# A change to a kernel

A Trainium2 kernel in raw Bass. Each change is traced through the code before it is run; then its result is given, and at the end why.

## The inputs

From the reference program:

~~~python
kernel_name = 'mk_flamingo_gated_d2_seqx_r8_1b9f37'
~~~

The reference program's inputs, by name, type and shape:

~~~text
x: float32 [16, 128, 256]
ctx_1024: float32 [16, 128, 128]
mask_BxS2_bf1: bool [16, 128]
g_xattn: float32 [2]
g_ffn: float32 [2]
L0_xattn_Wq: float32 [256, 2048]
L0_xattn_Wk: float32 [128, 2048]
L0_xattn_Wv: float32 [128, 2048]
L0_xattn_Wo: float32 [2048, 256]
L0_xattn_gq: float32 [128]
L0_xattn_gk: float32 [128]
L0_ffn_gate_W_packed: int32 [2048, 128]
L0_ffn_gate_scales: float32 [2048, 8]
L0_ffn_up_W_packed: int32 [2048, 128]
L0_ffn_up_scales: float32 [2048, 8]
L0_ffn_down_W_packed: int32 [256, 1024]
L0_ffn_down_scales: float32 [256, 64]
L1_xattn_Wq: float32 [256, 2048]
L1_xattn_Wk: float32 [128, 1024]
L1_xattn_Wv: float32 [128, 1024]
L1_xattn_Wo: float32 [2048, 256]
L1_ffn_W_router: float32 [8, 256]
L1_ffn_W_sgate: float32 [1, 256]
L1_ffn_Ws_gate_up: float32 [256, 1408]
L1_ffn_Ws_down: float32 [704, 256]
L1_ffn_We_gate_up: float32 [8, 256, 352]
L1_ffn_We_down: float32 [8, 176, 256]
~~~

## The kernel

This version passes the check below. Parts that the changes do not touch are left out, as marked.

~~~python
from contextlib import ExitStack
import concourse.bass as bass
from concourse import mybir
F32 = mybir.dt.float32
F32R = mybir.dt.float32r
I32 = mybir.dt.int32
U8 = mybir.dt.uint8
F8 = mybir.dt.float8e3
ALU = mybir.AluOpType
ACT = mybir.ActivationFunctionType
AX = mybir.AxisListType
P = 128
B = 16
D = 256
KD = D // P
H = 16
GB = 4
G = B // GB
N = GB * P
QH = 4
NQ = H // QH
EPS = 1e-5
MASKED = -float(2 ** 100)
SKV = 8
I_SH, I_MOE, E = 704, 176, 8
NF0 = 2048
def f32(ap):
    return ap.bitcast(F32)
class Core:
    def __init__(self, nc, ctx):
        self.nc, self.ctx = nc, ctx
        self.x = self.sb("x_sb", [P, B, D])
        self.ident = self.sb("ident", [P, P])
        self.gates = self.sb("gates", [P, 4])
        self.half = self.sb("half", [P, 16])
        self.bn, self.mv, self.rstd = self.sb("bn", [P, GB, 6]), self.sb("mv", [P, 7, GB]), self.sb("rstd", [P, GB])
        self.bank = [ctx.enter_context(nc.psum_tensor(f"bank{i}", [P, N], F32)) for i in range(8)]
        self.sems = []
        self.x_loaded = self.sem("x_loaded_first"), self.sem("x_loaded_rest")
    def sem(self, name):
        self.sems.append(self.nc.alloc_semaphore(name))
        return self.sems[-1]
    def recycle_semaphores(self, kept):
        self.nc.clear_and_free_semaphores([s for s in self.sems if s not in kept])
        self.sems = list(kept)
        self.nc.all_engine_barrier()
    def sb(self, name, shape, dt=F32):
        return self.ctx.enter_context(self.nc.sbuf_tensor(name, shape, dt))
    def two_views(self, name, shape, ctx):
        offset = (self.nc.sbuf_base + 31) // 32 * 32
        rounded = ctx.enter_context(self.nc.sbuf_tensor(f"{name}_lo", shape, F32R))
        return self.nc.alloc_sbuf_tensor_at(f"{name}_raw", shape, F32, offset=offset), rounded
def three_pass(nc, out, w, x, start, stop):
    nc.tensor.matmul(out, w[0], x[0], start=start, stop=False)
    nc.tensor.matmul(out, w[0], x[1], start=False, stop=False)
    return nc.tensor.matmul(out, w[1], x[0], start=False, stop=stop)
class TokenNorm:
    def __init__(self, nc, core, name, tiles=None):
        self.nc, self.core = nc, core
        self.bn, self.mv, self.rstd = tiles or (core.bn, core.mv, core.rstd)
        self.stats_ready, self.halves_ready, self.moments_ready, self.rstd_ready = self.sems = [
            core.sem(f"{n}_{name}") for n in ("stats_ready", "halves_ready", "moments_ready", "rstd_ready")]
    def statistics(self, dve, m):
        for b in range(GB):
            self.batch_statistics(m, b)
        self.moments(dve, m)
    def batch_statistics(self, m, b):
        self.nc.vector.bn_stats(self.bn[:, b, :], flat(self.core.x[:, bass.ds(m * GB + b, 1), :])).then_inc(self.stats_ready, 1)
# ... lines 69 to 81 left out
    def root(self, pool, m):
        pool.wait_ge(self.moments_ready, m + 1)
        self.nc.gpsimd.tensor_tensor(self.rstd[:, :], self.mv[:, 1, :], self.core.half[:, 0:GB], ALU.pow).then_inc(self.rstd_ready, 1)
    def normalise(self, dve, m, xn, ready):
        for b in range(GB):
            self.normalise_batch(dve, m, b, xn, ready)
    def normalise_batch(self, dve, m, b, xn, ready):
        if b == 0:
            dve.wait_ge(self.rstd_ready, m + 1)
        last = self.nc.vector.tensor_scalar(xn[:, b, :], flat(self.core.x[:, bass.ds(m * GB + b, 1), :]), self.mv[:, 0, b:b + 1],
                                            self.rstd[:, b:b + 1], ALU.subtract, ALU.mult)
        if b == GB - 1:
            last.then_inc(ready, 1)
def credit(name):
    return {"k_summed": 2, "pc_ready": 1, "out_read": 1}.get(name, 0)
def flat(ap):
    return ap.rearrange("p a b -> p (a b)")
class EarlyWeights:
    def __init__(self, nc, core, offset, a):
        def at(name, shape, first):
            return nc.alloc_sbuf_tensor_at(name, shape, F32, offset=offset + 4 * first)
        self.v, self.k, self.o = at("v_early", [P, SKV * P], 0), at("k_early", [P, SKV * P], SKV * P), at("o_early", [P, H, D], 2 * SKV * P)
        self.ctx = at("ctx_early", [P, B, P], 2 * SKV * P + H * D)
        self.loaded = {n: core.sem(f"{n}_early_loaded") for n in "vkoc"}
        self.a = a
    def load(self, sp):
        a = self.a
        sp.dma_start(self.v[:, :], a["L1_xattn_Wv"]).then_inc(self.loaded["v"], 16)
        sp.dma_start(self.k[:, :], a["L1_xattn_Wk"]).then_inc(self.loaded["k"], 16)
        sp.dma_start(self.ctx[:, :, :], a["ctx_1024"].rearrange("b s c -> s b c")).then_inc(self.loaded["c"], 16)
        sp.dma_start(self.o[:, :, :], a["L1_xattn_Wo"].rearrange("(h d) e -> d h e", d=P)).then_inc(self.loaded["o"], 16)
def prepare_attention(nc, core, layer, Wq, Wk, Wv, Wo, w, a, early, norm):
# ... lines 114 to 118 left out
    with ExitStack() as ctx:
        def sb(name, shape, dt=F32):
            return ctx.enter_context(nc.sbuf_tensor(f"{name}_p{layer}", shape, dt))
        def sem(name):
            return core.sem(f"{name}_p{layer}")
# ... lines 124 to 147 left out
        def is_product(n):
            return units[n][0] in ("vo", "m")
        def before(n):
            return sum(is_product(k) == is_product(n) for k in range(n))
        with nc.Block() as block:
# ... lines 153 to 173 left out
            if layer == 0:
                @block.gpsimd
                def _(pool):
                    nc.gpsimd.memset(core.ident[:, :], 0.0).then_inc(zeroed, 1)
                    nc.gpsimd.memset(core.half[:, :], -0.5).then_inc(made, 1)
                    pool.wait_ge(zeroed, 1)
                    nc.gpsimd.affine_select(out=core.ident[:, :], in_=core.ident[:, :], compare_op=ALU.not_equal,
                                            fill=1.0, base=0, pattern=[[-1, P]], channel_multiplier=1).then_inc(ident_made, 1)
                    pool.wait_ge(made, 1)
                    pool.wait_ge(raw_hi, 2)
                    nc.gpsimd.tensor_tensor(w["q"][1][:, 1, :], q_raw[:, 1, :], f32(w["q"][0][:, 1, :]), ALU.subtract)
            else:
                @block.gpsimd
                def _(pool):
                    norm.root(pool, 0)
# ... lines 189 to 227 left out
            def target(kind, i, part):
                if kind == "vo":
                    return flat(w["vo"][part][:, 2 * i:2 * i + 2, :])
                return w["q"][part].rearrange("p k (h c) -> p h k c", c=P)[:, 2 * i:2 * i + 2, :, :]
            def bank_view(n, kind):
                return core.bank[n % 8][:, :].rearrange("p (h k c) -> p h k c", h=2, k=KD) if kind == "m" else core.bank[n % 8][:, :]
# ... lines 234 to 258 left out
            def _(dve):
# ... lines 260 to 268 left out
                for n, (kind, i) in enumerate(units):
# ... lines 270 to 275 left out
                    nc.vector.tensor_tensor(target(kind, i, 1), bank_view(n, kind), f32(target(kind, i, 0)),
                                            ALU.subtract).then_inc(split_done, 1)
                if layer == 0:
                    dve.wait_ge(raw_hi, KD + 1)
# ... lines 280 to 308 left out
    def heads(names, i, k):
        group, j = divmod(k + i // GB - 1, NQ)
        if k + i // GB < G * NQ:
            order.extend((group, name, i % GB, j + 1) for name in names.split())
    def project(i, k):
        group, j = divmod(k - 1, NQ)
        if k < G * NQ:
            order.extend((group, name, i, j) for name in ("Q", "Qc"))
    def beside(words, g, routed):
        for word in words.split():
            name, i = word[:-1], int(word[-1])
            if name in ROUTE:
                if routed >= 0:
                    order.append((routed + 1, name, i, NQ - 1))
            elif name in NEXT:
                if g + 1 < G:
                    order.append((g, name, i, NQ - 1))
            elif g:
                order.append((g - 1, name, i, NQ))
# ... lines 328 to 359 left out
        elif name in ("SH", "XF", "WB", "E"):
# ... lines 361 to 364 left out
ROUTE = ("SR", "NA", "NM", "NB", "NX", "RT", "RL", "RS", "RQ", "RK", "PL", "SC")
NEXT = ("LNA", "LNB", "LA", "LM", "LB", "X", "CT", "CM", "CN")
PROJ = ("K", "Kc", "Kq", "Kr", "KN", "KH", "KT", "KTc", "Q", "Qc", "Qv", "Qq", "Qr", "Qp", "QT", "QTc")
RING = ("X", "CT", "K", "Q", "KT", "QT", "SR", "NX", "RT", "RK", "XF")
DRAINED = {"Kc": "K", "Qc": "Q", "Qv": "Q", "KTc": "KT", "QTc": "QT", "RL": "RT", "PL": "RK"}
def orders_of():
    def each(j, *names):
        return [(name, i, j) for i in range(4) for name in names]
# ... lines 373 to 389 left out
def attention(nc, core, layer, w, a, gate_up, norm, norm_after, packed, router):
    L = layer
    ctx_dram = a["ctx_1024"]
    with ExitStack() as ctx:
        def sb(name, shape, dt=F32):
            return ctx.enter_context(nc.sbuf_tensor(f"{name}_a{L}", shape, dt))
        def pair(name, shape):
            return [sb(f"{name}_{p}", shape, F32R) for p in ("hi", "lo")]
        sems = {}
        def sem(name):
            if name not in sems:
                sems[name] = core.sem(f"{name}_a{L}")
            return sems[name]
# ... lines 403 to 431 left out
        def out_of(b):
            return out_bank[b // 2][:, b % 2 * D:(b % 2 + 1) * D]
        def quads(g, j):
            return g * NQ + j
        def nth(per, m, i):
            return m * per + (i + 1)
        def round_of(name, g, j):
            if name in PROJ:
                return quads(g, j + 1)
            if name in NEXT:
                return g + 1
            if name in ROUTE:
                return max(g - 1, 0)
            if name == "E":
                return g
            return quads(g, j)
        per = {"X": 2, "CT": 2, "K": 4, "Q": 4, "KT": 4, "QT": 4, "NX": 2, "SR": 1, "RT": 1, "RK": 1, "XF": 2}
        filled = {n: sem(f"{n.lower()}_filled") for n in per if n not in ROUTE and n != "XF"}
        released = {"X": sem("x_split"), "CT": sem("ct_split"), "K": sem("k_copied"), "KT": sem("kt_copied"),
                    "Q": sem("q_tok_copied" if L == 0 else "q_copied"), "QT": sem("q_copied")}
# ... lines 452 to 464 left out
        def walk(emit):
            if L == 0:
                for s in orders["start"]:
                    emit("start", -1, *s)
                with emit.engine.Fori(0, G - 1) as g:
                    for s in orders["body"]:
                        emit("body", g, *s)
                for s in orders["last"]:
                    emit("last", G - 1, *s)
            else:
                for g, *s in flat_order:
                    emit("flat", g, *s)
        def bank_of(part, g, name, i, j):
            fill = (DRAINED.get(name, name), i, j)
            if L == 0:
                return proj_bank[rings[part][1][fill]] if fill in rings[part][1] else None
            return proj_bank[flat_ring.index((g, *fill)) % 2] if (g, *fill) in flat_ring else None
        with nc.Block() as block:
            @block.sync
            def _(sp):
                def load(g):
                    src = ctx_dram[bass.ds(g * GB, GB)].rearrange("b s c -> s b c")
                    sp.dma_start(ctx_raw[:, :, :], src).then_inc(sem("ctx_loaded"), 16)
# ... lines 488 to 669 left out
            def _(dve):
                def step(part, g, name, i, j):
# ... lines 672 to 694 left out
                    elif name == "X":
                        dve.wait_ge(sem("x_hi_ready"), nth(2, m, i))
                        nc.vector.tensor_tensor(xt[1][:, i, :], bank[:, :], f32(xt[0][:, i, :]), ALU.subtract).then_inc(sem("x_split"), 1)
                    elif name == "CT":
                        dve.wait_ge(sem("ct_hi_ready"), nth(2, m, i))
                        hi, lo = (flat(c[:, 2 * i:2 * i + 2, :]) for c in ct)
                        nc.vector.tensor_tensor(lo, bank[:, 0:2 * P], f32(hi), ALU.subtract).then_inc(sem("ct_split"), 1)
                    elif name == "Qv":
                        dve.wait_ge(filled["Q"], nth(4, m, i))
# ... lines 704 to 744 left out
                    elif name == "Tl":
                        dve.wait_ge(sem("pt_hi_ready"), nth(4, m, i))
                        nc.vector.tensor_tensor(pt[1][:, :], t_bank[:, :], f32(pt[0][:, :]), ALU.subtract).then_inc(sem("pt_ready"), 1)
                    elif name == "Cl":
                        dve.wait_ge(sem("pc_hi_ready"), nth(4, m, i))
                        hi, lo = (flat(c[:, j % 2, i, :, :]) for c in pc)
                        nc.vector.tensor_tensor(lo, c_bank[:, :], f32(hi), ALU.subtract).then_inc(sem("pc_ready"), 1)
                    elif name == "CM":
                        dve.wait_ge(sem("ctx_loaded"), m * 16 + 16)
                        mask = w["mask_col"][:, bass.ds(m * GB, GB)].unsqueeze(2).to_broadcast([P, GB, P])
                        nc.vector.tensor_tensor(cm[:, :, :], ctx_raw[:, :, :], mask, ALU.mult).then_inc(sem("ctx_masked"), 1)
                    elif name == "CN":
                        dve.wait_ge(sem("cn_hi_ready"), m + 1)
                        src = ctx_raw if L == 0 else cm
                        nc.vector.tensor_tensor(flat(cn[1][:, :, :]), flat(src[:, :, :]), f32(flat(cn[0][:, :, :])),
                                                ALU.subtract).then_inc(sem("cn_ready"), 1)
                    elif name == "E":
                        dve.wait_ge(sem("w_done"), g * H + (H if L == 0 or g < G - 1 else H - QH + 2 * i + 2))
# ... lines 763 to 770 left out
            def _(pool):
                def step(part, g, name, i, j):
# ... lines 773 to 779 left out
                    elif name == "Rp":
                        pool.wait_ge(sem("rden_ready"), nth(4, m, i))
                        scale = rden[:, i % 2, :].unsqueeze(2).to_broadcast([P, QH, P])
                        nc.gpsimd.tensor_tensor(probs[:, i % 2, :, :], probs[:, i % 2, :, :], scale, ALU.mult).then_inc(sem("probs_scaled"), 1)
                    elif name == "KN":
                        pool.wait_ge(sem("k_ss_ready"), m + 1)
                        nc.gpsimd.tensor_tensor(k_r[:, :], k_ss[:, :], core.half[:, :], ALU.pow).then_inc(sem("k_r_ready"), 1)
                        pool.wait_ge(sem("k_r_ready"), m + 1)
                    elif name == "KH":
                        pool.wait_ge(sem("k_copied"), nth(4, m, i))
                        keys = k_raw[:, i, :].rearrange("p (h d) -> p h d", d=P)
                        scale = k_r[:, i * QH:(i + 1) * QH].unsqueeze(2).to_broadcast([P, QH, P])
                        nc.gpsimd.tensor_tensor(keys, keys, scale, ALU.mult).then_inc(sem("kh_ready"), 1)
                    elif name == "Qp":
                        pool.wait_ge(sem("q_ss_ready"), nth(4, m, i))
                        nc.gpsimd.tensor_tensor(q_r[:, (j + 1) % 2, i, :], q_ss[:, i, :], core.half[:, 0:QH], ALU.pow).then_inc(sem("q_norm_ready"), 1)
                step.engine = pool
                walk(step)
def flamingo(nc, a, out):
    with ExitStack() as whole:
# ... lines 800 to 802 left out
        for layer in range(2):
# ... lines 804 to 807 left out
            else:
                whole.enter_context(nc.sbuf_tensor("router_space", [P, ROUTER_SPACE // 4], F32))
                router = Router(nc, core, a, shared_space)
            home = (nc.sbuf_base + 31) // 32 * 32
            with ExitStack() as ctx:
                def pair(name, shape):
                    return [ctx.enter_context(nc.sbuf_tensor(f"{name}_{p}{layer}", shape, F32R)) for p in ("hi", "lo")]
                def sb(name, shape, dt=F32):
                    return ctx.enter_context(nc.sbuf_tensor(f"{name}{layer}", shape, dt))
# ... lines 817 to 839 left out
class PackedWeights:
    BLOCK = 32
    CODE_BITS = 0xB8 - 256 << 24
    W = 3 * P
    def __init__(self, nc, core, a, offset):
        self.nc, self.a = nc, a
        def at(name, shape, dt=F32):
            tile = nc.alloc_sbuf_tensor_at(f"{name}_dq", shape, dt, offset=self.end)
            self.end += 4 * int(shape[1] if len(shape) == 2 else shape[1] * shape[2] * shape[3])
            return tile
        self.end = offset
        self.words = at("words", [P, NF0 // P, 3, P], I32)
        self.scale_raw = at("scale_raw", [P, 3 * P])
        self.scale = at("scale", [P, NF0 // P, 3, 8])
        self.loaded = core.sem("packed_loaded")
    def load(self, sp):
        a = self.a
        def rows(v):
            return v.rearrange("(t p) c -> p t c", p=P)
        for m, name in enumerate(("gate", "up")):
            sp.dma_start(self.words[:, :, m, :], rows(a[f"L0_ffn_{name}_W_packed"])).then_inc(self.loaded, 16)
            sp.dma_start(self.scale_raw[:, m * P:(m + 1) * P].rearrange("p (t c) -> p t c", c=8), rows(a[f"L0_ffn_{name}_scales"])).then_inc(self.loaded, 16)
        for e in range(KD):
            sp.dma_start(self.words[:, :, 2, e * (P // 2):(e + 1) * (P // 2)],
                         a["L0_ffn_down_W_packed"][e * P:(e + 1) * P].rearrange("p (t c) -> p t c", c=P // 2)).then_inc(self.loaded, 16)
        sp.dma_start(self.scale_raw[:, 2 * P:3 * P].rearrange("p (e c) -> p e c", e=KD),
                     a["L0_ffn_down_scales"].rearrange("(e p) c -> p e c", p=P)).then_inc(self.loaded, 16)
    LOADS = 7
class SharedFront:
# ... lines 869 to 871 left out
        def at(name, shape, *kinds):
            tiles = [nc.alloc_sbuf_tensor_at(f"{name}_{view}", shape, dt, offset=self.end) for view, dt in kinds]
            self.end += 4 * shape[1] * shape[2]
            return tiles
        self.end = offset
        self.ws_raw, ws_lo = at("ws", [P, KD, 2 * I_SH], ("raw", F32), ("lo", F32R))
        self.we_raw, self.we_lo = at("we", [P, KD, 2 * E * I_MOE], ("raw", F32), ("lo", F32R))
# ... lines 879 to 883 left out
    def load(self, dma, a):
        dma.dma_start(self.ws_raw[:, :, :], a["L1_ffn_Ws_gate_up"].rearrange("(k c) n -> c k n", c=P)).then_inc(self.loaded, 16)
        for k in range(KD):
            dma.dma_start(self.we_raw[:, k, :].rearrange("p (e n) -> p e n", e=E),
                          a["L1_ffn_We_gate_up"][:, k * P:(k + 1) * P, :].rearrange("e c n -> c e n")).then_inc(self.loaded, 16)
    def columns(self, i):
        return [slice(half * I_SH + i * P, half * I_SH + min((i + 1) * P, I_SH)) for half in range(2)]
    def xt_of(self, part, k, m):
        return self.xt[part][:, m, k * N:(k + 1) * N]
    def transpose_tokens(self, m, k, bank):
        for b in range(GB):
            last = self.nc.tensor.transpose(bank[:, b * P:(b + 1) * P], self.router.pay[:, m * GB + b, k * P:(k + 1) * P], self.core.ident[:, :])
        last.then_inc(self.filled, 1)
    def tokens_hi(self, act, m, k, bank):
        act.wait_ge(self.filled, 2 * m + k + 1)
        self.nc.scalar.activation(self.xt_of(0, k, m), bank[:, :], ACT.Copy).then_inc(self.x_hi_ready, 1)
    def tokens_lo(self, dve, m, k, bank):
        dve.wait_ge(self.x_hi_ready, 2 * m + k + 1)
        self.nc.vector.tensor_tensor(self.xt_of(1, k, m), bank[:, :], f32(self.xt_of(0, k, m)), ALU.subtract).then_inc(self.released, 1)
    def weights_hi(self, act, i):
        if i == 0:
            act.wait_ge(self.loaded, 16 * 3)
        for cols in self.columns(i):
            self.nc.scalar.activation(self.ws[0][:, :, cols], self.ws_raw[:, :, cols], ACT.Copy).then_inc(self.ws_hi, 1)
    def weights_lo(self, dve, i):
        for half, cols in enumerate(self.columns(i)):
            dve.wait_ge(self.ws_hi, 2 * i + half + 1)
            last = self.nc.vector.tensor_tensor(self.ws[1][:, :, cols], self.ws_raw[:, :, cols], f32(self.ws[0][:, :, cols]), ALU.subtract)
        last.then_inc(self.ws_split, 1)
def feed_forward(nc, core, early, norm, packed):
    NT = NF0 // P
    LAG = 2
    with ExitStack() as ctx:
        def sb(name, shape, dt=F32):
            return ctx.enter_context(nc.sbuf_tensor(f"{name}_f0", shape, dt))
        def pair(name, shape):
            return [sb(f"{name}_{p}", shape, F32R) for p in ("hi", "lo")]
        sems = {}
        def sem(name):
            if name not in sems:
                sems[name] = core.sem(f"{name}_f0")
            return sems[name]
# ... lines 926 to 930 left out
        def xt_of(part, k, m):
            return xt[part][:, bass.ds((m * KD + k) * N, N)]
# ... lines 933 to 940 left out
        def out_of(b):
            return out_bank[b // 2][:, b % 2 * D:(b % 2 + 1) * D]
        ahead = {3: ["LNA 0"], 5: ["LNB 0"], 7: ["X 0", "X 1"]}
        late = {10: ["LNA 0"], 12: ["LNB 0"], 14: ["X 0", "X 1"]}
        def steps(*words, groups=0):
            return [(word.split()[0], int(word.split()[1]), groups) for word in words]
        def dequantised(i):
            return steps(*([f"CO {i + 4}"] if i + 4 < NT else []), *([f"VA {i + 3}"] if i + 3 < NT else []),
                         *([f"DG {i + 2}", f"DD {i + 2}"] if i + 2 < NT else []))
        def group_order(finish, prepare):
            rest = ["FLUSH 0"] + [f"D {i}" for i in range(NT - LAG, NT)]
            order = []
            for i in range(NT):
                order += steps(f"GU {i}") + (steps(*rest, groups=-1) if finish and i == 0 else [])
                order += steps("E 1", groups=-1) if finish and i == 1 else []
                order += steps(f"A {i}")
                order += steps("E 0", groups=-1) if finish and i == 0 else []
                order += [] if finish else dequantised(i)
                order += steps(f"D {i - LAG}") if i >= LAG else []
                order += steps(*(ahead if finish else late).get(i, []), groups=1) if prepare else []
            return order + (steps(*rest, "E 0", "E 1") if not prepare else [])
# ... lines 962 to 972 left out
        def nth(n, m, i):
            return m * n + (i + 1)
        def walk(emit):
            for s in orders["start"]:
                emit("start", 0, *s)
            with emit.engine.Fori(1, G - 1) as g:
                for s in orders["body"]:
                    emit("body", g, *s)
            for s in orders["last"]:
                emit("last", G - 1, *s)
        def wait_past(engine, semaphore, count):
            if not isinstance(count, int) or count > 0:
                engine.wait_ge(semaphore, count)
        with nc.Block() as block:
            @block.sync
            def _(sp):
                sp.wait_ge(sem("value_ready"), 2 * NT)
                early.load(sp)
            @block.tensor
            def _(pe):
                def bank_free(part, g, step):
                    ring, slots = rings[part]
                    k = ring.index(step)
                    if k >= 2 or part != "start":
                        before, gb = (ring, g) if k >= 2 else (rings["body"][0], g - 1)
                        n, i, groups = before[k - 2]
                        pe.wait_ge(released[n], nth(per[n], gb + groups, i))
                    return misc[slots[step]]
# ... lines 1001 to 1046 left out
                def split_hi(m, i):
                    act.wait_ge(sem("up_read"), m * NT + i + 1)
                    nc.scalar.activation(hs[0][:, i % (LAG + 1), :], hid[:, i % 2, :], ACT.Copy).then_inc(sem("h_hi_ready"), 1)
# ... lines 1050 to 1072 left out
            def _(dve):
                def split_lo(m, i):
                    dve.wait_ge(sem("h_hi_ready"), m * NT + i + 1)
                    s = i % (LAG + 1)
                    nc.vector.tensor_tensor(hs[1][:, s, :], hid[:, i % 2, :], f32(hs[0][:, s, :]), ALU.subtract).then_inc(sem("h_ready"), 1)
                def step(part, g, name, i, groups):
                    m = g + groups
# ... lines 1080 to 1084 left out
                    elif name == "X":
                        dve.wait_ge(sem("x_hi_ready"), nth(2, m, i))
                        nc.vector.tensor_tensor(xt_of(1, i, m), bank[:, :], f32(xt_of(0, i, m)),
                                                ALU.subtract).then_inc(released["X"], 1)
                    elif name == "SC":
                        dve.wait_ge(packed.loaded, 16 * packed.LOADS)
# ... lines 1091 to 1106 left out
                    elif name == "DG":
                        dve.wait_ge(sem("dg_hi_ready"), i + 1)
                        hi, lo = (v[:, :, :, i * P:(i + 1) * P] for v in gu)
                        nc.vector.tensor_tensor(lo, bank[:, :].rearrange("p (s k n) -> p s k n", s=2, k=KD), f32(hi),
                                                ALU.subtract).then_inc(released["DG"], 1)
                    elif name == "DD":
                        dve.wait_ge(sem("dd_hi_ready"), i + 1)
                        hi, lo = (v[:, i, :] for v in w_down)
                        nc.vector.tensor_tensor(lo, bank[:, 0:D], f32(hi), ALU.subtract).then_inc(released["DD"], 1)
                    elif name == "A":
                        wait_past(dve, sem("h_ready"), m * NT + max(i - 1, 0))
# ... lines 1118 to 1149 left out
REGION = 17 * P
TILES = (2 * B * P + E * (P - 1)) // P
PAY = D + 2
SLOTS = 6
EI = I_MOE // 2
TOGETHER = 3
NF = E + 1
ROUTER_SPACE = 33792
class Router:
    def __init__(self, nc, core, a, offset):
        self.nc, self.core, self.a, self.end = nc, core, a, offset
        def at(name, shape, dt=F32):
            size = 4
            for n in shape[1:]:
                size *= n
            tile = nc.alloc_sbuf_tensor_at(f"{name}_r", shape, dt, offset=self.end)
            self.end += (size + 31) // 32 * 32
            return tile
        def sem(name):
            return core.sem(f"{name}_r")
        self.pay_space = offset
        self.pay = at("pay", [P, B, PAY])
        self.before, self.ones = at("before", [P, P], F32R), at("ones", [P, P], F32R)
# ... lines 1173 to 1190 left out
        self.rows_in = nc.dram_tensor("rows_in", (E * REGION, PAY), F32, kind="Internal").ap()
# ... lines 1192 to 1198 left out
    def load(self, sp):
        sp.dma_start(self.raw[0:1, :], self.a["L1_ffn_W_sgate"]).then_inc(self.loaded, 16)
        sp.dma_start(self.raw[1:NF, :], self.a["L1_ffn_W_router"]).then_inc(self.loaded, 16)
    def tensor_step(self, pe, name, m, i, bank):
# ... lines 1203 to 1212 left out
        elif name == "RT":
            if m == 0:
                pe.wait_ge(self.released["SR"], 1)
            pe.wait_ge(self.released["NX"], 2 * m + 2)
            for b in range(GB):
                for k in range(KD):
# ... lines 1219 to 1233 left out
    def scalar_step(self, act, name, m, i, bank):
# ... lines 1235 to 1238 left out
        elif name == "NX":
            act.wait_ge(self.filled["NX"], 2 * m + i + 1)
            if m and i == 0:
                act.wait_ge(self.filled["RT"], m)
            nc.scalar.activation(self.tokens[:, i, :], bank[:, :], ACT.Copy).then_inc(self.released["NX"], 1)
        elif name == "RL":
            act.wait_ge(self.shifted_ready, m + 1)
            nc.scalar.activation(flat(self.expd[:, :, :]), flat(self.shifted[:, :, :]), ACT.Exp).then_inc(self.exp_ready, 1)
    def chained(self, dve, ins):
        self.steps += 1
        ins.then_inc(self.router_step, 1)
        dve.wait_ge(self.router_step, self.steps)
    def vector_step(self, dve, name, m, i, bank):
# ... lines 1252 to 1261 left out
        elif name == "RL":
            dve.wait_ge(self.filled["RT"], m + 1)
            nc.vector.tensor_copy(logit[:, :, :], bank[:, 0:64].rearrange("p (b r) -> p b r", r=16)[:, :, 0:NF]).then_inc(self.released["RT"], 1)
            dve.wait_ge(self.released["RT"], m + 1)
            self.chained(dve, nc.vector.tensor_reduce(self.lmax[:, :], logit[:, :, 1:NF], AX.X, ALU.max))
            nc.vector.tensor_scalar(shifted[:, :, 0:1], logit[:, :, 0:1], -1.0, None, ALU.mult)
            nc.vector.tensor_tensor(shifted[:, :, 1:NF], logit[:, :, 1:NF], self.lmax[:, :].unsqueeze(2).to_broadcast([P, GB, E]),
                                    ALU.subtract).then_inc(self.shifted_ready, 1)
        elif name == "RS":
            dve.wait_ge(self.exp_ready, m + 1)
# ... lines 1272 to 1276 left out
        elif name == "RQ":
# ... lines 1278 to 1286 left out
            else:
                self.chained(dve, nc.vector.tensor_tensor(above[:, :, :, :], above[:, :, :, :], ties[:, :, :, :], ALU.add))
                self.chained(dve, nc.vector.tensor_reduce(rank[:, :, :], above[:, :, :, :], AX.X, ALU.add))
                if m:
                    dve.wait_ge(self.filled["RK"], m)
                nc.vector.tensor_scalar(self.member[:, :], flat(rank[:, :, :]), 2.0, None, ALU.is_lt).then_inc(self.member_ready, 1)
                nc.vector.tensor_scalar(chosen[:, 0, :, :], rank[:, :, :], 0.0, None, ALU.is_equal)
                self.chained(dve, nc.vector.tensor_scalar(chosen[:, 1, :, :], rank[:, :, :], 1.0, None, ALU.is_equal))
        elif name == "PL" and i == 0:
            if m == 0:
                dve.wait_ge(self.counted, 6)
            dve.wait_ge(self.filled["RK"], m + 1)
            placed = bank[:, 0:GB * E].rearrange("p (b e) -> p b e", e=E)
            nc.vector.tensor_tensor(facts[:, 0, :, :], placed, self.base[:, m:m + 1, :].to_broadcast([P, GB, E]), ALU.add)
            nc.vector.tensor_tensor(self.base[:, m + 1, :], self.base[:, m, :], bank[:, 64:64 + E], ALU.add).then_inc(self.released["RK"], 1)
        elif name == "PL":
            dve.wait_ge(self.released["RK"], m + 1)
            prod = self.prod
            self.chained(dve, nc.vector.tensor_tensor(prod[:, :, :, :], chosen[:, :, :, :].rearrange("p r b e -> p r (b e)").unsqueeze(2).to_broadcast([P, 2, 3, GB * E]),
# ... lines 1306 to 1311 left out
    def scatter(self, row, where, out, done):
        self.nc.gpsimd.indirect_dma_start(out, bass.IndirectOffsetOnAxis(where, 0), row, None).then_inc(done, 16)
    def gpsimd_step(self, pool, name, m, i, bank):
        nc, before, tri, base = self.nc, self.before, self.tri, self.base
        if name == "SR":
            nc.gpsimd.memset(f32(self.ones[:, :]), 1.0).then_inc(self.ones_made, 1)
            nc.gpsimd.memset(f32(before[:, :]), 1.0).then_inc(self.ones_made, 1)
            nc.gpsimd.memset(tri[:, :, :], 1.0).then_inc(self.tri_made, 1)
            for tile, pattern, first, lanes in ((self.pay[:, :, D:D + 1], [[2 * P, B]], 0, 2), (self.facts[:, 2, :, :], [[0, GB], [1, E]], 0, 0),
                                                (base[:, 0, :], [[REGION, E]], 0, 0), (self.lane[:, :], [[0, 1]], 0, 1),
                                                (self.spill[:, :], [[P, 40]], 2 * B * P, 1), (self.number[:, :], [[1, 40]], 0, 0)):
                nc.gpsimd.iota(tile, pattern, base=first, channel_multiplier=lanes, allow_small_or_imprecise_dtypes=True).then_inc(self.counted, 1)
            pool.wait_ge(self.ones_made, 2)
            nc.gpsimd.affine_select(out=before[:, :], in_=f32(before[:, :]), compare_op=ALU.is_gt, fill=0.0, base=0,
                                    pattern=[[1, P]], channel_multiplier=-1).then_inc(self.ones_made, 1)
            pool.wait_ge(self.tri_made, 1)
            nc.gpsimd.affine_select(out=tri[:, :, :], in_=tri[:, :, :], compare_op=ALU.is_gt, fill=0.0, base=0,
                                    pattern=[[1, E], [-1, E]], channel_multiplier=0).then_inc(self.tri_made, 1)
        elif name == "NM":
            self.norm.root(pool, m)
        elif name == "SC":
            b = m * GB + i
            pool.wait_ge(self.places_ready, m + 1)
            for r in range(2):
                self.scatter(self.pay[:, b, :], self.row_of[:, r, b:b + 1], self.rows_in[:, :], self.rows_sent)
def routed_feed_forward(nc, core, a, out_dram, gate_up, router, home):
    sems = {}
    def sem(name):
        if name not in sems:
            sems[name] = core.sem(f"{name}_f1")
        return sems[name]
    def at(name, offset, shape, dt=F32):
        return nc.alloc_sbuf_tensor_at(f"{name}_f1", shape, dt, offset=offset)
    ws, we_raw, we_lo = gate_up.ws, gate_up.we_raw, gate_up.we_lo
    xt_space, xt_of = gate_up.xt_space, gate_up.xt_of
    we_hi = at("we_hi", home, [P, KD, E * 2 * I_MOE], F32R)
# ... lines 1348 to 1351 left out
    def behind(name, shape, dt=F32):
        size = 4
        for n in shape[1:]:
            size *= n
        free[0] += size
        return at(name, free[0] - size, shape, dt)
    we = [we_hi, we_lo]
    de_space = free[0]
    de_raw, de_lo = behind("de_raw", [P, 2, E, D]), at("de_lo", de_space, [P, 2, E, D], F32R)
    de = [behind("de_hi", [P, 2, E, D], F32R), de_lo]
    hs = [behind(f"hs_{n}", [P, 3, N], F32R) for n in ("hi", "lo")]
    act_space = free[0]
    act_g = behind("act_g", [P, 2, N])
    assert free[0] <= nc.sbuf_usable_end
    ds = [at("ds_hi", router.end, [P, SLOTS, D], F32R), ds_lo]
    expert_f, first, local, expert_i, row_i = [at(n, router.scratch + 160 * k, [P, 40], t) for k, (n, t) in enumerate(
        (("expert_f", F32), ("first", F32), ("local", F32), ("expert_i", I32), ("row_i", I32)))]
    past, pad_rows = at("past", router.scratch + 800, [P, 40, E]), at("pad_rows", router.scratch + 2080, [P, PAY])
    number, spill, goal, dest, base = router.number, router.spill, router.goal, router.dest, router.base
    lo_space = xt_space + 4 * G * KD * N
    xs_raw, y_sb = at("xs_raw", xt_space, [P, 3, PAY]), at("y_sb", xt_space + 4 * KD * N, [P, 3, D])
    e_act, e_hid = at("e_act", act_space, [P, 2, I_MOE]), at("e_hid", act_space + 2 * 4 * I_MOE, [P, 2, I_MOE])
    xs = [at(f"xs_{n}", lo_space + 2048 * k, [P, 2, KD * P], F32R) for k, n in enumerate(("hi", "lo"))]
    ht = [at(f"ht_{n}", lo_space + 4096 + 2048 * k, [P, 2, 2 * P], F32R) for k, n in enumerate(("hi", "lo"))]
    de_flat = [v[:, :, :, :].rearrange("p c e d -> p c (e d)") for v in de]
    y_tok = [at(f"y_tok{k}", space, [P, 2, GB, 2 * D]) for k, space in enumerate((router.pay_space, home))]
    y_tok = [y_tok[m // 2][:, m % 2, :, :] for m in range(G)]
    rows_out = nc.dram_tensor("rows_out", (2 * B * P + TILES * P, D), F32, kind="Internal").ap()
    by_token = rows_out[0:2 * B * P].rearrange("(b s r) d -> s b (r d)", s=P, r=2)
    out_bank, misc, g_bank, u_bank = core.bank[0:2], core.bank[2:4], core.bank[4:6], core.bank[6:8]
    AHEAD = 15
    LAST = G - 1
    def width(i):
        return min(P, I_SH - i * P)
    def out_of(b):
        return out_bank[b // 2][:, b % 2 * D:(b % 2 + 1) * D]
    extras = {
        0: ["NB 3 0", "NB 3 1", "NB 3 2", "NB 3 3", "SD 0", "SD 1", "SC 2 0", "SC 2 1", "SC 2 2", "SC 2 3", "SE 0", "SE 1"],
        1: ["NX 3 0", "NX 3 1", "SD 2", "SD 3", "SD 4", "SD 5", "SE 2"],
        2: ["X 1 0", "X 1 1", "RT 3", "SE 3"],
        3: ["RL 3"],
        4: ["RS 3", "RQ 3 0", "SE 4", "SE 5"],
        5: ["RQ 3 1", "SE 6", "SE 7"],
        6: ["RK 3", "SX 0", "SX 1"],
        7: ["PL 3 0", "PL 3 1", "SC 3 0", "SC 3 1", "SC 3 2", "SC 3 3", "SX 2"],
        8: ["TB 0", "SX 3"],
        9: ["X 2 0", "X 2 1", "SX 4"],
        10: ["X 3 0", "X 3 1", "SX 5"],
        11: ["SX 6"],
        12: ["SX 7"],
        18: ["CB 0 0"], 19: ["CB 0 1", "CB 1 0"], 20: ["CB 1 1"], 21: ["CB 2 0", "CB 2 1"], 22: ["CB 3 0"], 23: ["CB 3 1"],
    }
    def steps(*words):
        return [(w.split()[0], *(int(n) for n in w.split()[1:])) for w in words]
    def finish(m):
        return steps(f"FL {m}", f"D {m} 4", f"D {m} 5")
    def slot(s):
        m, i = divmod(s, SLOTS)
        out = steps(f"GU {s}")
        if i == 0 and s:
            out += finish(m - 1)
        if m and i == 1:
            out += steps(f"E {m - 1} 1")
        out += steps(f"A {s}")
        if i == 0 and s:
            out += steps(f"E {m - 1} 0")
        if i >= 2:
            out += steps(f"D {m} {i - 2}")
        return out + steps(*extras.get(s, []))
    order = steps("NA 3 0", "NA 3 1", "NA 3 2", "NA 3 3", "NM 3")
    for s in range(AHEAD):
        order += slot(s)
    order += steps("XT 0")
    for j in range(TILES + 1):
        order += steps(f"XT {j + 1}") if j + 1 < TILES else []
        order += steps(f"GE {j}") if j < TILES else []
        order += steps(f"HT {j - 1}") if j else []
        order += steps(f"DN {j - 2}") if j >= 2 else []
    order += slot(AHEAD)[:1] + steps(f"DN {TILES - 1}") + slot(AHEAD)[1:]
    for s in range(AHEAD + 1, G * SLOTS):
        order += slot(s)
    order += finish(LAST) + steps(f"E {LAST} 0", f"E {LAST} 1")
    filled = {"X": gate_up.filled, "XT": sem("xt_filled"), **router.filled}
    released = {"X": gate_up.released, "XT": sem("xt_released"), **router.released}
    ring = [s for s in order if s[0] in filled]
    def count(step):
        name, arg = step[0], step[1:]
        if name in ("X", "NX"):
            return 2 * arg[0] + arg[1] + 1
        return arg[0] + 1
    def bank_of(step):
        return misc[ring.index(step) % 2]
    def routing_bank(step):
        fill = {"RL": ("RT", *step[1:]), "PL": ("RK", step[1])}.get(step[0], step)
        return bank_of(fill) if fill in ring else None
    def routing(step):
        return step[0], step[1], step[2] if len(step) > 2 else 0, routing_bank(step)
    with nc.Block() as block:
        @block.sync
        def _(sp):
# ... lines 1452 to 1455 left out
            for c in range(2):
                sp.dma_start(de_raw[0:EI, c, :, :], a["L1_ffn_We_down"][:, c * EI:(c + 1) * EI, :].rearrange("e p d -> p e d")).then_inc(sem("de_loaded"), 16)
            sp.wait_ge(sem("table_ready"), 1)
            sp.wait_ge(sem("up_filled"), SLOTS)
# ... lines 1460 to 1486 left out
        def _(pe):
            def ring_bank(step):
                k = ring.index(step)
                if k >= 2:
                    old = ring[k - 2]
                    pe.wait_ge(released[old[0]], count(old))
                return misc[k % 2]
            experts = []
            for step in order:
# ... lines 1496 to 1538 left out
                elif name == "GE":
# ... lines 1540 to 1548 left out
                    if j == 0:
                        pe.wait_ge(sem("we_split"), E)
                    if j < 2:
                        pe.wait_ge(sem("gate_freed"), AHEAD)
# ... lines 1553 to 1567 left out
                elif name == "DN":
                    j, = arg
                    pe.wait_ge(sem("ht_ready"), j + 1)
                    if j == 0:
                        pe.wait_ge(sem("de_split"), E)
                    for c in range(2):
                        last = three_pass(nc, u_bank[j % 2][:, D:2 * D], [v[0:EI, j % 2, c * P:(c + 1) * P] for v in ht],
# ... lines 1575 to 1577 left out
        def _(act):
            def split_hi(s):
                r = width(s % SLOTS)
                act.wait_ge(sem("up_freed"), s + 1)
                nc.scalar.activation(hs[0][0:r, s % 3, :], hid[0:r, s % 2, :], ACT.Copy).then_inc(sem("h_hi_ready"), 1)
            for step in order:
# ... lines 1584 to 1594 left out
                elif name == "SE":
                    e, = arg
                    cols = slice(e * 2 * I_MOE, (e + 1) * 2 * I_MOE)
                    nc.scalar.activation(we[0][:, :, cols], we_raw[:, :, cols], ACT.Copy).then_inc(sem("we_hi"), 1)
                elif name == "SX":
                    e, = arg
                    if e == 0:
                        act.wait_ge(sem("de_loaded"), 32)
                    nc.scalar.activation(de[0][0:EI, :, e, :], de_raw[0:EI, :, e, :], ACT.Copy).then_inc(sem("de_hi"), 1)
                elif name == "A":
                    s, = arg
# ... lines 1606 to 1619 left out
                elif name == "GE":
                    j, = arg
                    act.wait_ge(sem("ge_filled"), j + 1)
                    if j >= 2:
                        act.wait_ge(sem("e_hid_ready"), j - 1)
                    nc.scalar.activation(e_act[:, j % 2, :], g_bank[j % 2][:, 0:I_MOE], ACT.Silu).then_inc(sem("e_act_ready"), 1)
                elif name == "HT":
                    j, = arg
                    act.wait_ge(sem("ht_filled"), j + 1)
                    if j >= 2:
                        act.wait_ge(sem("dn_filled"), j - 1)
                    nc.scalar.activation(ht[0][0:EI, j % 2, :], u_bank[j % 2][0:EI, 0:2 * P], ACT.Copy).then_inc(sem("ht_hi_ready"), 1)
                elif name == "DN":
                    j, = arg
# ... lines 1634 to 1638 left out
        def _(dve):
            def split_lo(s):
                r = width(s % SLOTS)
                dve.wait_ge(sem("h_hi_ready"), s + 1)
                nc.vector.tensor_tensor(hs[1][0:r, s % 3, :], hid[0:r, s % 2, :], f32(hs[0][0:r, s % 3, :]), ALU.subtract).then_inc(sem("h_ready"), 1)
            def chained(ins):
                router.chained(dve, ins)
# ... lines 1646 to 1665 left out
                chained(nc.vector.tensor_scalar(goal[:, :], expert_f[:, :], float(E), n[:, 0:1], ALU.is_ge, ALU.mult))
                chained(nc.vector.scalar_tensor_tensor(out=expert_f[:, :], in0=expert_f[:, :], scalar=float(E), in1=expert_f[:, :], op0=ALU.is_lt, op1=ALU.mult))
                chained(nc.vector.scalar_tensor_tensor(out=first[:, :], in0=expert_f[:, :], scalar=float(REGION), in1=goal[:, :], op0=ALU.mult, op1=ALU.add))
                nc.vector.tensor_copy(expert_i[:, :], expert_f[:, :])
                nc.vector.scalar_tensor_tensor(out=row_i[:, :], in0=local[:, :], scalar=float(P), in1=first[:, :], op0=ALU.mult,
                                               op1=ALU.add).then_inc(sem("table_ready"), 1)
            for step in order:
                name, arg = step[0], step[1:]
                bank = bank_of(step) if step in ring else None
                if name in ROUTE:
                    router.vector_step(dve, *routing(step))
                elif name == "X":
                    gate_up.tokens_lo(dve, *arg, bank)
                elif name == "SD":
                    i, = arg
                    dve.wait_ge(sem("ds_hi"), i + 1)
                    nc.vector.tensor_tensor(ds[1][0:width(i), i, :], ds_raw[0:width(i), i, :], f32(ds[0][0:width(i), i, :]),
                                            ALU.subtract).then_inc(sem("ds_split"), 1)
                elif name == "A":
                    s, = arg
                    r = width(s % SLOTS)
                    if s >= 2:
                        dve.wait_ge(sem("h_ready"), s - 1)
                    dve.wait_ge(sem("gate_freed"), s + 1)
                    nc.vector.tensor_tensor(hid[0:r, s % 2, :], act_g[0:r, s % 2, :], u_bank[s % 2][0:r, :], ALU.mult).then_inc(sem("up_freed"), 1)
                    if s % SLOTS:
                        split_lo(s - 1)
                elif name == "FL":
                    m, = arg
                    split_lo(m * SLOTS + SLOTS - 1)
                elif name == "E":
                    m, half = arg
                    dve.wait_ge(sem("down_done"), (m + 1) * SLOTS)
                    if m == LAST:
                        dve.wait_ge(sem("combined"), G)
                    for t in range(2):
                        b = m * GB + 2 * half + t
                        last = nc.vector.scalar_tensor_tensor(out=core.x[:, b, :], in0=out_of(2 * half + t), scalar=router.gate_s[:, b:b + 1],
                                                              in1=core.x[:, b, :], op0=ALU.mult, op1=ALU.add)
                    last.then_inc(sem("out_freed"), 1)
                elif name == "TB":
                    table()
                elif name == "XT":
                    j, = arg
                    dve.wait_ge(sem(f"xs_loaded{j % 3}"), 16 * (j // 3 + 1))
                    nc.vector.scalar_tensor_tensor(out=goal[:, j:j + 1], in0=xs_raw[:, j % 3, D + 1:D + 2], scalar=expert_f[:, j:j + 1],
                                                   in1=xs_raw[:, j % 3, D:D + 1], op0=ALU.not_equal, op1=ALU.add).then_inc(sem("goal_ready"), 1)
                    dve.wait_ge(sem("xs_hi_ready"), j + 1)
                    nc.vector.tensor_tensor(xs[1][:, j % 2, :], bank[:, 0:KD * P], f32(xs[0][:, j % 2, :]), ALU.subtract).then_inc(released["XT"], 1)
                    dve.wait_ge(sem("goal_ready"), j + 1)
                    nc.vector.tensor_tensor(dest[:, j:j + 1], goal[:, j:j + 1], spill[:, j:j + 1], ALU.min).then_inc(sem("dest_ready"), 1)
                elif name == "GE":
                    j, = arg
                    dve.wait_ge(sem("e_act_ready"), j + 1)
                    if j >= 2:
                        dve.wait_ge(sem("ht_filled"), j - 1)
                    nc.vector.tensor_tensor(e_hid[:, j % 2, :], e_act[:, j % 2, :], g_bank[j % 2][:, I_MOE:2 * I_MOE], ALU.mult).then_inc(sem("e_hid_ready"), 1)
                elif name == "HT":
                    j, = arg
                    dve.wait_ge(sem("ht_hi_ready"), j + 1)
                    nc.vector.tensor_tensor(ht[1][0:EI, j % 2, :], u_bank[j % 2][0:EI, 0:2 * P], f32(ht[0][0:EI, j % 2, :]), ALU.subtract).then_inc(sem("ht_ready"), 1)
                elif name == "CB":
                    m, r = arg
                    if r == 0:
                        dve.wait_ge(sem(f"y_back{m}"), 16)
                        if m < LAST:
                            dve.wait_ge(sem("out_freed"), 2 * m + 2)
                    else:
                        dve.wait_ge(sem("half_combined"), m + 1)
                    for b in range(GB):
                        here = core.x[:, m * GB + b, :]
                        last = nc.vector.scalar_tensor_tensor(out=here, in0=y_tok[m][:, b, r * D:(r + 1) * D], scalar=router.gate_w[:, r, m * GB + b:m * GB + b + 1],
                                                              in1=here, op0=ALU.mult, op1=ALU.add)
                    last.then_inc(sem("combined" if r else "half_combined"), 1)
        @block.gpsimd
        def _(pool):
            for step in order:
                name, arg = step[0], step[1:]
                if name in ROUTE:
                    router.gpsimd_step(pool, *routing(step))
                elif name == "SE":
                    e, = arg
                    cols = slice(e * 2 * I_MOE, (e + 1) * 2 * I_MOE)
                    pool.wait_ge(sem("we_hi"), e + 1)
                    nc.gpsimd.tensor_tensor(we[1][:, :, cols], we_raw[:, :, cols], f32(we[0][:, :, cols]), ALU.subtract).then_inc(sem("we_split"), 1)
                elif name == "SX":
                    e, = arg
                    pool.wait_ge(sem("de_hi"), e + 1)
                    nc.gpsimd.tensor_tensor(de[1][0:EI, :, e, :], de_raw[0:EI, :, e, :], f32(de[0][0:EI, :, e, :]), ALU.subtract).then_inc(sem("de_split"), 1)
                elif name == "TB":
                    pool.wait_ge(router.filled["RT"], G)
                    nc.gpsimd.memset(pad_rows[:, :], 0.0).then_inc(sem("pads_made"), 1)
                    pool.wait_ge(sem("pads_made"), 1)
                    nc.gpsimd.memset(pad_rows[:, D:D + 1], float(2 ** 20)).then_inc(sem("pads_made"), 1)
                    pool.wait_ge(sem("pads_made"), 2)
                    pool.wait_ge(sem("pads_placed"), 1)
                    for e in range(E):
                        router.scatter(pad_rows[:, :], router.pad_row[:, e:e + 1], router.rows_in[:, :], router.rows_sent)
                elif name == "DN":
                    j, = arg
                    pool.wait_ge(sem("dest_ready"), j + 1)
                    pool.wait_ge(sem("y_ready"), j + 1)
                    router.scatter(y_sb[:, j % 3, :], dest[:, j:j + 1], rows_out[:, :], sem(f"y_sent{j % 3}"))
_INS = ["x", "ctx_1024", "mask_BxS2_bf1", "g_xattn", "g_ffn",
        "L0_xattn_Wq", "L0_xattn_Wk", "L0_xattn_Wv", "L0_xattn_Wo", "L0_xattn_gq", "L0_xattn_gk",
        "L0_ffn_gate_W_packed", "L0_ffn_gate_scales", "L0_ffn_up_W_packed", "L0_ffn_up_scales",
        "L0_ffn_down_W_packed", "L0_ffn_down_scales", "L1_xattn_Wq", "L1_xattn_Wk", "L1_xattn_Wv", "L1_xattn_Wo",
        "L1_ffn_W_router", "L1_ffn_W_sgate", "L1_ffn_Ws_gate_up", "L1_ffn_Ws_down", "L1_ffn_We_gate_up", "L1_ffn_We_down"]
def kernel(**inputs):
    import numpy as np
    import concourse.bacc as bacc
    from concourse.bass_utils import run_bass_kernel_spmd
    nc = bacc.Bacc("TRN2", target_bir_lowering=False, num_devices=1)
    arrays, aps = {}, {}
    for name in _INS:
        v = np.ascontiguousarray(inputs[name])
        if v.dtype == np.bool_:
            v = v.view(np.uint8)
        arrays[f"in_{name}"] = v
        aps[name] = nc.dram_tensor(f"in_{name}", v.shape, mybir.dt.from_np(v.dtype), kind="ExternalInput").ap()
    out = nc.dram_tensor("out", (B, P, D), F32, kind="ExternalOutput").ap()
# ... lines 1787 to 1790 left out
~~~

## The check

Each version is built for the chip and then run in the instruction-level simulator with its race detector on. The run must end, and the outputs must be finite and agree with the reference within bounds. A version can fail by a data race, a semaphore race, a deadlock, NaN or inf, wrong values, a read of memory that it has not written, or a refusal by the build. The simulator fills memory that was never written with NaN and refuses most reads of bytes that still belong to an earlier tile.

## Change 1, to the kernel above

~~~diff
--- before.py
+++ after.py
@@ -1386,19 +1386,20 @@
     def out_of(b):
         return out_bank[b // 2][:, b % 2 * D:(b % 2 + 1) * D]
     extras = {
-        0: ["NB 3 0", "NB 3 1", "NB 3 2", "NB 3 3", "SD 0", "SD 1", "SC 2 0", "SC 2 1", "SC 2 2", "SC 2 3", "SE 0", "SE 1"],
-        1: ["NX 3 0", "NX 3 1", "SD 2", "SD 3", "SD 4", "SD 5", "SE 2"],
-        2: ["X 1 0", "X 1 1", "RT 3", "SE 3"],
-        3: ["RL 3"],
-        4: ["RS 3", "RQ 3 0", "SE 4", "SE 5"],
-        5: ["RQ 3 1", "SE 6", "SE 7"],
-        6: ["RK 3", "SX 0", "SX 1"],
-        7: ["PL 3 0", "PL 3 1", "SC 3 0", "SC 3 1", "SC 3 2", "SC 3 3", "SX 2"],
-        8: ["TB 0", "SX 3"],
-        9: ["X 2 0", "X 2 1", "SX 4"],
-        10: ["X 3 0", "X 3 1", "SX 5"],
-        11: ["SX 6"],
-        12: ["SX 7"],
+        0: ["NB 3 0", "NB 3 1", "NB 3 2", "NB 3 3", "SD 0", "SD 1", "SC 2 0", "SC 2 1", "SC 2 2", "SC 2 3"],
+        1: ["NX 3 0", "NX 3 1", "SD 2", "SD 3", "SD 4", "SD 5", "SE 0"],
+        2: ["RT 3", "SE 1", "X 1 0", "X 1 1"],
+        3: ["RL 3", "SE 2"],
+        4: ["RS 3", "RQ 3 0"],
+        5: ["RQ 3 1", "SE 3"],
+        6: ["RK 3", "SE 4"],
+        7: ["PL 3 0", "PL 3 1", "SC 3 0", "SC 3 1", "SC 3 2", "SC 3 3", "SE 5"],
+        8: ["TB 0"],
+        9: ["X 2 0", "X 2 1", "SE 6"],
+        10: ["X 3 0", "X 3 1", "SE 7"],
+        11: ["SX 0", "SX 1", "SX 2"],
+        12: ["SX 3", "SX 4"],
+        13: ["SX 5", "SX 6", "SX 7"],
         18: ["CB 0 0"], 19: ["CB 0 1", "CB 1 0"], 20: ["CB 1 1"], 21: ["CB 2 0", "CB 2 1"], 22: ["CB 3 0"], 23: ["CB 3 1"],
     }
     def steps(*words):
@@ -1693,6 +1694,15 @@
                 elif name == "FL":
                     m, = arg
                     split_lo(m * SLOTS + SLOTS - 1)
+                elif name == "SE":
+                    e, = arg
+                    cols = slice(e * 2 * I_MOE, (e + 1) * 2 * I_MOE)
+                    dve.wait_ge(sem("we_hi"), e + 1)
+                    nc.vector.tensor_tensor(we[1][:, :, cols], we_raw[:, :, cols], f32(we[0][:, :, cols]), ALU.subtract).then_inc(sem("we_split"), 1)
+                elif name == "SX":
+                    e, = arg
+                    dve.wait_ge(sem("de_hi"), e + 1)
+                    nc.vector.tensor_tensor(de[1][0:EI, :, e, :], de_raw[0:EI, :, e, :], f32(de[0][0:EI, :, e, :]), ALU.subtract).then_inc(sem("de_split"), 1)
                 elif name == "E":
                     m, half = arg
                     dve.wait_ge(sem("down_done"), (m + 1) * SLOTS)
@@ -1743,15 +1753,6 @@
                 name, arg = step[0], step[1:]
                 if name in ROUTE:
                     router.gpsimd_step(pool, *routing(step))
-                elif name == "SE":
-                    e, = arg
-                    cols = slice(e * 2 * I_MOE, (e + 1) * 2 * I_MOE)
-                    pool.wait_ge(sem("we_hi"), e + 1)
-                    nc.gpsimd.tensor_tensor(we[1][:, :, cols], we_raw[:, :, cols], f32(we[0][:, :, cols]), ALU.subtract).then_inc(sem("we_split"), 1)
-                elif name == "SX":
-                    e, = arg
-                    pool.wait_ge(sem("de_hi"), e + 1)
-                    nc.gpsimd.tensor_tensor(de[1][0:EI, :, e, :], de_raw[0:EI, :, e, :], f32(de[0][0:EI, :, e, :]), ALU.subtract).then_inc(sem("de_split"), 1)
                 elif name == "TB":
                     pool.wait_ge(router.filled["RT"], G)
                     nc.gpsimd.memset(pad_rows[:, :], 0.0).then_inc(sem("pads_made"), 1)
~~~

### Trace

1. The diff, hunk by hunk.
   - Hunk 1 alters `extras`. "SE e" moves from slots 0-5 to slots 1-10, and "SX e" moves from slots 6-12 to slots 11-13. In slot 2 the words become "RT 3", "SE 1", "X 1 0", "X 1 1", where "X 1 0", "X 1 1" stood before "RT 3". It touches `order`, `ring`, the two `misc` banks, and `released`/`filled` for X and RT.
   - Hunk 2 adds "SE" and "SX" branches on the vector engine. They touch `we[1]`, `we_raw`, `we[0]`, `de[1]`, `de_raw`, `de[0]` and the semaphores `we_hi`, `de_hi`, `we_split`, `de_split`.
   - Hunk 3 removes the same two branches from gpsimd, with the waits on `we_hi` and `de_hi`.

2. Hunk 1, SE and SX timing. The scalar engine walks the same `order`: "SE" increments `we_hi`, and "SX" waits `de_loaded` at 32 and increments `de_hi`. SE 0 is in slot 1 and SE 7 in slot 10. SX 0 is in slot 11 and SX 7 in slot 13. `AHEAD` is 15, so slots 0 to 14 come before the expert loop. The tensor engine waits `we_split` at E = 8 at GE 0 and `de_split` at 8 at DN 0. Each word appears once per e, so both counts reach 8 before those steps. This part closes.

3. Hunk 1, the ring. `ring = [s for s in order if s[0] in filled]`, and the printed steps with such names are X, NX, RT, RK and XT. `bank_of` gives `misc[ring.index(step) % 2]`, and `ring_bank` does, for k >= 2, `pe.wait_ge(released[old[0]], count(old))` with `old = ring[k - 2]`. The steps before slot 0 are NA and NM. NA, NB and NM fill no bank: `RING` does not name them, and no printed line gives them a `filled` entry. Slot 0 has NB, SD and SC words (before the change also SE words), none of them fills.
   - Before the change: k0 NX 3 0, k1 NX 3 1, k2 X 1 0, k3 X 1 1, k4 RT 3, k5 RK 3, k6 X 2 0.
   - After the change: k0 NX 3 0, k1 NX 3 1, k2 RT 3, k3 X 1 0, k4 X 1 1, k5 RK 3, k6 X 2 0.

4. Ring waits after the change, by hand.
   - RT 3 (k2) waits for the release of NX 3 0: `released["NX"]` at 2*3+0+1 = 7, done by the scalar engine in slot 1. It closes.
   - X 1 0 (k3) waits for NX 3 1: count 8, also slot 1. It closes.
   - X 1 1 (k4) waits for RT 3: `released["RT"]` at 3 + 1 = 4.
   - RK 3 (k5) waits for X 1 0: count 3, slot 2.
   - X 2 0 (k6) waits for X 1 1: count 4, slot 2.

   The question is who brings `released["RT"]` to 4, and when.

5. The release of RT. The vector engine's "RL" branch has `dve.wait_ge(self.filled["RT"], m + 1)`, then `tensor_copy(logit ...)` from the bank with `.then_inc(self.released["RT"], 1)`. Each RL m adds one, and the same branch confirms the scale with `dve.wait_ge(self.released["RT"], m + 1)`. The value 4 therefore needs RL 3, which is in slot 3 of `extras`, after every word of slot 2. `DRAINED` also names RL as the drain of RT. In the passing version X 2 0 was the fill that depended on RT 3, at slot 9, well after RL 3.

6. Does the vector engine reach RL 3 without X 1 1? Its loop walks `order`. In slot 2 it meets "X 1 0" and "X 1 1" and calls `gate_up.tokens_lo(dve, *arg, bank)`. With m = 1, k = 1 that is `dve.wait_ge(self.x_hi_ready, 2 * m + k + 1)`, value 4. Only `tokens_hi` increments `x_hi_ready` in the printed code, once per (m, k), behind `act.wait_ge(self.filled, 2 * m + k + 1)`, value 4. `filled` is incremented by the last transpose of `transpose_tokens`, so the fourth increment is the X 1 1 fill on the tensor engine. Values 1 and 2 belong to group 0 (XF in attention, per = 2) and 3 to X 1 0.

7. Can anything reorder this? The waits are emitted in program order on each engine's own stream, and this kernel has explicit semaphores, with no scheduler to move them. The Trainium skill (page on the TensorEngine) allows only LDWEIGHTS to be pulled ahead on TensorE; matmuls stay in order, and the vector queue is strict FIFO. RL 3 cannot overtake the blocked X 1 1 wait. The cycle is: the tensor engine at X 1 1 waits on `released["RT"]` >= 4; the vector engine must first pass X 1 1's `x_hi_ready` >= 4; the scalar engine gives that after `filled` >= 4; the tensor engine has not issued that transpose. The dispatch lines for X on the tensor and scalar engines are left out, but `ring_bank` and the two helpers are printed, and any fill through the ring takes that wait. The suspicion stands.

8. Hunk 2, operands. `we[1]` is the F32R view of the same bytes as `we_raw`; each write covers the element just read, after `we_hi` says the scalar copy has read it. The pattern of output and first input is identical, and `tensor_tensor` has no 2x_2P split, by the Trainium skill's VectorE page, so the in-place write is element-aligned. All three operands are in SBUF with partition start 0, so no quadrant difference arises. `de` over rows 0 to 87 is the same. It closes.

9. Hunk 3, removed waits. Gpsimd loses only `we_hi` and `de_hi` waits, which moved with the instructions. Its remaining "TB" and "DN" waits are on other semaphores. Nothing else on gpsimd depended on the moved blocks in the printed lines. It closes.

10. Weighing. The move of the splits to the vector engine is sound by the printed lines. The reorder in slot 2 is not: the two-bank ring makes X 1 1 reuse the bank of RT 3, whose drain RL 3 is queued on the vector engine behind X 1 1's own drain. That cycle is fixed by program order and holds on every schedule, in slot 2, before any expert tile is reached. The forecast is a deadlock.

Verdict before the run: it deadlocks (chance of passing: 3 in 100).

### Result

The version deadlocked.

~~~text
DeadlockException: Deadlock detected!
simulate(): machine quiescent with 26 timeline(s) still parked — deadlock:
  core 0 I-11568: parked on SemWait { wait: SyncWait { sync_type: semaphore, id: 181, ant_name: Some("table_ready_f1"), wait_mode: sem_ge_imm, wait_value: Some(1), wait_reg: None }, receive_overhead_ns: 0 }
  core 0 I-12028: parked on SemWait { wait: SyncWait { sync_type: semaphore, id: 120, ant_name: Some("rt_released_r"), wait_mode: sem_ge_imm, wait_value: Some(4), wait_reg: None }, receive_overhead_ns: 29 }
  core 0 I-14943: parked on SemWait { wait: SyncWait { sync_type: semaphore, id: 134, ant_name: Some("x_filled_f1"), wait_mode: sem_ge_imm, wait_value: Some(4), wait_reg: None }, receive_overhead_ns: 8 }
[cut]
~~~

## Trying a fix

Steps 4 to 7 found this: `rt_released_r` at 4 is the X 1 1 fill's wait, `x_filled_f1` at 4 its `tokens_hi`; `table_ready_f1` is collateral. The message is cut. Both X fills must precede RT 3, as before; the other slots keep each drain clear.

~~~diff
--- before.py
+++ after.py
@@ -1389,5 +1389,5 @@
         0: ["NB 3 0", "NB 3 1", "NB 3 2", "NB 3 3", "SD 0", "SD 1", "SC 2 0", "SC 2 1", "SC 2 2", "SC 2 3"],
         1: ["NX 3 0", "NX 3 1", "SD 2", "SD 3", "SD 4", "SD 5", "SE 0"],
-        2: ["RT 3", "SE 1", "X 1 0", "X 1 1"],
+        2: ["X 1 0", "X 1 1", "RT 3", "SE 1"],
         3: ["RL 3", "SE 2"],
         4: ["RS 3", "RQ 3 0"],
~~~

X 1 0 and X 1 1 now wait only for the two NX releases of slot 1, RT 3 waits for X 1 0, RK 3 for X 1 1, and X 2 0 for RL 3, long past. The weight splits stay on the vector engine, each behind `we_hi` or `de_hi`, and reach 8 before GE 0 and DN 0. The remaining risk is a left-out line that relies on the splits' old engine or slots. Chance of passing: 91 in 100.

The patched version passed the check.

The pass confirms the slot 2 order together with the splits on the vector engine; hunks 2 and 3 were not tested alone, and the patched version was not run on a chip. The patch cures the fault and gives up only the places of RT 3 and SE 1 ahead of X 1 0 and X 1 1. "Both X fills must precede RT 3" is too strong: X 1 0, RT 3, X 1 1 closes too, as X 1 1 then waits for X 1 0.

## Why change 1 failed

On two banks, `ring_bank` makes a fill wait for the release of `ring[k - 2]`, and each engine meets its waits in the sequence of `order`. A fill may therefore not stand two places after one whose drain is queued, on its engine, behind a wait that needs the new fill. Before the change, RT 3's bank was next taken by X 2 0 in slot 9, after RL 3 in slot 3. The cycle follows from the code's semaphores, so a chip would hang as well (not run).

The trace in hindsight. The forecast was right, and by the real cause. Steps 3 to 7 decided it, and they hold.

Step 6 rested partly on left-out lines for group 0's increments, and step 7 on the unprinted dispatch of X; the message supports both. The vector engine's wait on `x_hi_ready` is not among the printed lines of the cut message; it is read from `tokens_lo`. The patched version keeps the splits of hunks 2 and 3 on the vector engine and passes, so the check bears out what steps 8 and 9 say of the moved splits.

To carry over. When fills are reordered on a ring of two banks, list the ring anew and, for each fill, check that the drain of the fill two places earlier comes in its engine's order before any wait there that needs, directly or through another engine, the new fill or something the filling engine issues after it.
